# Hand-over of the first two adjacency units between the Scalar, Vector and DMA queues at the start of the safe path

A Trainium2 kernel in raw Bass, reviewed for correctness before it was run.

## The reference

~~~python
import numpy as np
import jax
import jax.numpy as jnp
def _softmax(x, axis=-1):
    return jax.nn.softmax(x, axis=axis)
def _gelu(x):
    return jax.nn.gelu(x, approximate=True)
def _silu(x):
    return jax.nn.silu(x)
def _sigmoid(x):
    return jax.nn.sigmoid(x)
def _layernorm(x, axis=-1, eps=1e-5):
    m = jnp.mean(x, axis=axis, keepdims=True)
    v = jnp.var(x, axis=axis, keepdims=True)
    return (x - m) / jnp.sqrt(v + eps)
def _scatter_add(tgt, idx, src, axis=0):
    return tgt.at[idx].add(src)
def _segment_sum(src, seg, n):
    return jax.ops.segment_sum(src, seg, n)
kernel_name = 'mk_adj_preln_d1_adj_128_b05fe6'
def setup_inputs(seed: int = 0):
    np.random.seed(seed)
    _w = jnp.asarray
    def _rec_inputs():
        import jax
        import jax.numpy as jnp
        _gk = jax.random.key(seed)
        x = -0.000929 + 1 * jax.random.normal(jax.random.fold_in(_gk, 1), (8192, 128), jnp.float32)
        _a = jax.random.bernoulli(jax.random.fold_in(_gk, 2), 0.000488281, (8192, 8192))
        _a = jnp.logical_or(_a, jnp.swapaxes(_a, -1, -2))
        _a = jnp.logical_or(_a, jnp.eye(8192, dtype=bool))
        adj = _a.astype(jnp.int32)
        return x, adj
    x, adj = _rec_inputs()
    def _L0_gnn_setup():
        import jax, jax.numpy as jnp
        import numpy as np
        N = 8192
        IN_F = 128
        OUT_F = 128
        ALPHA = 0.2
        NEG_INF = -9000000000000000.0
        key = jax.random.key(seed)
        k1, k2, k3, k4 = jax.random.split(key, 4)
        h = jax.random.normal(k1, (N, IN_F), dtype=jnp.float32)
        adj = jax.random.randint(k2, (N, N), 0, 2, dtype=jnp.int32)
        W = jax.random.normal(k3, (IN_F, OUT_F), dtype=jnp.float32) * (1.0 / np.sqrt(IN_F))
        limit = 1.414 * np.sqrt(6.0 / (2 * OUT_F + 1))
        a = jax.random.uniform(k4, (2 * OUT_F, 1), dtype=jnp.float32, minval=-limit, maxval=limit)
        return {'h': h, 'adj': adj, 'W': W, 'a': a}
    _L0_gnn_all = _L0_gnn_setup()
    _L0_gnn_in = {k: v for k, v in _L0_gnn_all.items() if k in ('W', 'a', )}
    del _L0_gnn_all
    return {
        "x": x,
        "adj": adj,
        "L0_gnn_W": _L0_gnn_in["W"],
        "L0_gnn_a": _L0_gnn_in["a"],
    }
def reference(x, adj, L0_gnn_W, L0_gnn_a):
    import jax
    import jax.numpy as jnp
    def _L0_gnn_ref(h, adj, W, a):
        import jax, jax.numpy as jnp
        import numpy as np
        N = 8192
        IN_F = 128
        OUT_F = 128
        ALPHA = 0.2
        NEG_INF = -9000000000000000.0
        Wh = h @ W
        a1 = a[:OUT_F, 0]
        a2 = a[OUT_F:, 0]
        s1 = Wh @ a1
        s2 = Wh @ a2
        e = jax.nn.leaky_relu(s1[:, None] + s2[None, :], negative_slope=ALPHA)
        masked = jnp.where(adj > 0, e, NEG_INF)
        attention = jax.nn.softmax(masked, axis=1)
        h_prime = attention @ Wh
        return jax.nn.elu(h_prime)
    h = jnp.maximum(_layernorm(x, axis=-1), 0.0)
    x = x + _L0_gnn_ref(h, adj, L0_gnn_W, L0_gnn_a)
    return x
_drawn_inputs = setup_inputs
def setup_inputs(seed=0):
    import zlib
    import numpy as np
    out = dict(_drawn_inputs(seed))
    spreads = {}
    factors = {}
    for name, (base, spread) in spreads.items():
        noise = np.random.default_rng([zlib.crc32(name.encode()), seed]).standard_normal(out[name].shape)
        drawn = base * np.exp(spread * noise) if base else spread * noise
        out[name] = jnp.asarray(drawn.astype(out[name].dtype))
    for name, factor in factors.items():
        out[name] = (out[name] * factor).astype(out[name].dtype)
    return out
~~~

## The kernel before

This version failed with a data race:

~~~text
RaceCondition: Single-core race (core 0)
WRITE(raw) without proper synchronization with prior op READ(raw) which is Activation instruction #30, but this WRITE is only synchronized with Activation instructions through #29. The current op is SDMA packets on HWDGE queue of SP (qSPDynamicHW) engines 0,1,2,3,4,5,6,7,8,9,10,11,12,13,14,15 (#35 on engine 0).
Prior Instruction I-1889 : ACT Activation wait:S[raw_in0]>=64 out=[dt.uint8@gate_set:[[8192, 128], [256, 16], [1, 128]]] in=[dt.int32@raw_set:[[16384, 128], [256, 16], [1, 128]], 0, 1, 0] func=ActivationFunctionType.Sign  update:S[first_gates]++1
Current Instruction I-100 :  SP DMACopy wait:S[gate_ready]>=1 out=[dt.int32@raw_set:[[16384, 32], [256, 16], [1, 256]]] in=[dt.int32@in_adj_set+2048:[[8192, 128], [2097152, 4], [1, 256]]] queue=qSPDynamicHW mode=Copy oob_is_err=True cce_op=AluOpType.bypass single_packet=False ant_dge_precooked=False  update:S[raw_in0]+=16
~~~

Parts that the change does not touch are left out, as marked.

~~~python
from contextlib import ExitStack
import concourse.bass as bass
from concourse import mybir
ALU = mybir.AluOpType
ACT = mybir.ActivationFunctionType
AX_X = mybir.AxisListType.X
F32 = mybir.dt.float32
BF16 = mybir.dt.bfloat16
I32 = mybir.dt.int32
U8 = mybir.dt.uint8
P = 128
SLOPE = 0.2
MASKED = -9000000000000000.0
LN_EPS = 1e-5
SAFE_SPREAD = 45.0
TINY = 2.0 ** -98
QUAD = 4
SQ = 32
RUN = 256
WORDS = RUN // QUAD
WB = WORDS // SQ
CHUNK = 4 * RUN
STEPS = CHUNK // P
BAND = CHUNK
TILES = BAND // P
UNIT = BAND // 2
BLOCKS = UNIT // SQ
RAW_SLOTS = 4
GATE_SLOTS = 2
WT_SLOTS = 4
GROUP = QUAD
BANK_TILES = 3
def graph_attention(nc, x, adj, w, a, out):
    N, F = x.shape
    NT = N // P
    BANDS = N // BAND
    CHUNKS = N // CHUNK
    UNITS = 2 * CHUNKS
    GROUPS = NT // GROUP
    FD = F + 1
    FE = F + 2
    PAIR = 2 * STEPS
    PAIRS = CHUNKS // 2
    BAND_STEPS = NT
    GATHER = QUAD
    EARLY = 2
    AHEAD = 2
    NORM = float(F) ** 0.5
    assert F == P and BANDS % 2 == 0 and BANDS == CHUNKS and UNITS % RAW_SLOTS == 0 and STEPS % WT_SLOTS == 0
    assert STEPS == 2 * GROUP and TILES == WB * QUAD
    r_rows = nc.dram_tensor("r_rows", (NT, P), F32).ap()
    with ExitStack() as ctx:
        def sb(name, shape, dt=F32):
            return ctx.enter_context(nc.sbuf_tensor(name, shape, dt))
        def sem(name):
            return ctx.enter_context(nc.semaphore(name))
# ... lines 57 to 106 left out
        ps = ctx.enter_context(nc.psum_tensor("ps", [P, 8, 512], F32))
# ... lines 108 to 130 left out
        z_ready, z_turned, r_ready, rt_ready = sem("z_ready"), sem("z_turned"), sem("r_ready"), sem("rt_ready")
        first_gates, first_half, first_turned = sem("first_gates"), sem("first_half"), sem("first_turned")
        gate_ready, turned_ready = sem("gate_ready"), sem("turned_ready")
        weights_ready, weights_used = sem("weights_ready"), sem("weights_used")
# ... lines 135 to 228 left out
                    for t in range(TILES):
                        sp.wait_ge(g_adj_free, k * TILES + (t + 1))
                        for group in range(4):
                            sp.dma_start(adj_rows[group * SQ:(group + 1) * SQ, :],
                                         adj_tiles[group, t // QUAD, t % QUAD][:, bass.ds(k, 1), :]
                                         .rearrange("y k j -> y (k j)")).then_inc(g_adj, 16)
            with sp.If(safe(sp)):
                safe_path()
                sp.nop()
            with sp.Else():
                general_path()
                sp.nop()
            sp.nop()
        @block.gpsimd
        def _(pool):
            links = [0]
            def link(ins):
                links[0] += 1
                ins.then_inc(pool_chain, 1)
                pool.wait_ge(pool_chain, links[0])
            link(nc.gpsimd.memset(identf[:, :], 0.0))
            nc.gpsimd.affine_select(out=identf[:, :], in_=identf[:, :], compare_op=ALU.not_equal, fill=1.0,
                                    base=0, pattern=[[-1, P]], channel_multiplier=1).then_inc(consts, 1)
            nc.gpsimd.memset(ones[:, :], 1.0).then_inc(consts, 1)
            nc.gpsimd.memset(tiny[:, :], TINY).then_inc(consts, 1)
            nc.gpsimd.memset(mean_rows[:, :, :], 0.0).then_inc(consts, 1)
            def normalise(n, odd):
                row = [P, GROUP, F]
                t = slice((2 * n + odd) * GROUP, (2 * n + odd + 1) * GROUP)
                to = xn[n % 2][:, odd * GROUP:(odd + 1) * GROUP, :]
                link(nc.gpsimd.tensor_tensor(to, xs[:, t, :], mean[:, t].unsqueeze(2).to_broadcast(row), ALU.subtract))
                nc.gpsimd.tensor_tensor(to, to, scale[:, t].unsqueeze(2).to_broadcast(row), ALU.mult).then_inc(xn_pool, 1)
            for n in range(EARLY):
                pool.wait_ge(norm_ready, n + 1)
                normalise(n, 1)
            def late_variances(n):
                pool.wait_ge(stats_done, 2 * n + 2)
                part = slice(n * STEPS, (n + 1) * STEPS)
                even, odd = stats[:, part, 0:3], stats[:, part, 3:6]
                nc.gpsimd.tensor_tensor(late_dif[:, :], even[:, :, 1], odd[:, :, 1], ALU.subtract)
                nc.gpsimd.tensor_tensor(late_var[:, :], even[:, :, 2], odd[:, :, 2], ALU.add)
                link(nc.gpsimd.tensor_tensor(late_total[:, :], even[:, :, 1], odd[:, :, 1], ALU.add))
                link(nc.gpsimd.tensor_tensor(late_dif[:, :], late_dif[:, :], late_dif[:, :], ALU.mult))
                link(nc.gpsimd.tensor_scalar(late_dif[:, :], late_dif[:, :], F / 4, F * LN_EPS, ALU.mult, ALU.add))
                nc.gpsimd.tensor_tensor(late_var[:, :], late_var[:, :], late_dif[:, :], ALU.add).then_inc(late_ready, 1)
                r = scale[:, part]
                pool.wait_ge(seed_ready, n - EARLY + 1)
                for k in range(3):
                    of = seed[:, :].bitcast(F32) if k == 0 else r
                    link(nc.gpsimd.tensor_tensor(root[:, :], of, of, ALU.mult))
                    link(nc.gpsimd.tensor_tensor(root[:, :], root[:, :], late_var[:, :], ALU.mult))
                    link(nc.gpsimd.tensor_scalar(root[:, :], root[:, :], -0.5, 1.5, ALU.mult, ALU.add))
                    link(nc.gpsimd.tensor_tensor(r, of, root[:, :], ALU.mult))
                link(nc.gpsimd.tensor_tensor(root[:, :], late_total[:, :], r, ALU.mult))
                link(nc.gpsimd.tensor_scalar(shift[:, part], root[:, :], -0.5, None, ALU.mult))
                pool.sem_inc(norm_ready, 1)
            late_variances(EARLY)
            link(nc.gpsimd.tensor_scalar(mean[:, EARLY * STEPS:(EARLY + 1) * STEPS], late_total[:, :], 0.5, None, ALU.mult))
            pool.wait_ge(xt_ready, 2)
            normalise(EARLY, 0)
            normalise(EARLY, 1)
            for n in range(EARLY + 1, CHUNKS):
                late_variances(n)
            base = links[0]
            def general_path():
                LINKS = 3
                pool.sem_inc(g_hacc_free, 2)
                def finish_tile(k, t):
                    done = [0]
                    tile = k * TILES + t
                    half = t % 2
                    def chained(ins):
                        done[0] += 1
                        ins.then_inc(pool_chain, 1)
                        pool.wait_ge(pool_chain, tile * LINKS + (base + done[0]))
                    pool.wait_ge(g_rden, tile + 1)
                    chained(nc.gpsimd.tensor_tensor(g_hp, g_hacc[half][:, 0:F], rden[:, half, 0, 0:1].to_broadcast([P, F]),
                                                    ALU.mult))
                    pool.sem_inc(g_hacc_free, 1)
                    nc.gpsimd.tensor_scalar(g_n, g_hp, 0.0, None, ALU.min).then_inc(g_neg, 1)
                    chained(nc.gpsimd.tensor_scalar(g_hp, g_hp, 0.0, -1.0, ALU.max, ALU.add))
                    if not isinstance(k, int) or t >= 2:
                        pool.wait_ge(g_stored[half], k * (TILES // 2 * 64) + t // 2 * 64)
                    chained(nc.gpsimd.tensor_tensor(
                        g_o[half], g_hp, xs[:, bass.ds(tile, 1), :].rearrange("p t f -> p (t f)"), ALU.add))
                    pool.wait_ge(g_exp, tile + 1)
                    nc.gpsimd.tensor_tensor(g_o[half], g_o[half], g_n, ALU.add).then_inc(g_out, 1)
                    pool.wait_ge(g_out, tile + 1)
                    for group in range(4):
                        part = slice(group * SQ, (group + 1) * SQ)
                        rows = out_runs[group][:, bass.ds(k, 1), t // QUAD, (t % QUAD) * F:(t % QUAD + 1) * F]
                        pool.dma_start(rows.rearrange("y k f -> y (k f)"), g_o[half][part, :])\
                            .then_inc(g_stored[half], 16)
                for t in range(TILES):
                    finish_tile(0, t)
                with pool.Fori(1, BANDS) as k:
                    for t in range(TILES):
                        finish_tile(k, t)
                for half in range(2):
                    pool.wait_ge(g_stored[half], NT // 2 * 64)
            with pool.If(safe(pool)):
                pool.nop()
            with pool.Else():
                general_path()
                pool.nop()
            pool.nop()
        @block.scalar
        def _(act):
            for k in range(EARLY + AHEAD):
                for group in (2, 3):
                    load_x(act, k, group)
            for u in range(2):
                load_unit(act, 0, u, (2, 3))
            def normalise(n, odd):
                if odd == 0:
                    act.wait_ge(norm_ready, n + 1)
                    if n >= 2:
                        act.wait_ge(xt_ready, 2 * n - 2)
                for u in range(GROUP):
                    t = (2 * n + odd) * GROUP + u
                    ins = nc.scalar.activation(xn[n % 2][:, odd * GROUP + u, :], xs[:, t, :], ACT.Identity,
                                               bias=shift[:, t:t + 1], scale=scale[:, t:t + 1])
                ins.then_inc(xn_act, 1)
            def relu(g):
                act.wait_ge(xt_ready, g + 1)
                if g >= 2:
                    act.wait_ge(wh_done, g - 1)
                nc.scalar.activation(ht[:, g % 2, :], ps[:, xt_bank(g), :], ACT.Relu, scale=NORM,
                                     accum_out=hsum[:, g:g + 1]).then_inc(ht_ready, 1)
            def pairs(columns):
                return columns.rearrange("p (b t) -> p b t", b=2)
            def source_factors(g):
                act.wait_ge(wh_done, g + 1)
                act.wait_ge(bias_ready, 1)
                tiles = slice(g * GROUP, (g + 1) * GROUP)
                s2 = product_banks(g)[:, :, F::FE]
                nc.scalar.activation(pairs(wh[:, tiles, F]), s2, ACT.Exp, bias=bias[:, 0:1], scale=SLOPE)
                nc.scalar.activation(pairs(beta[:, tiles]), s2, ACT.Exp, bias=bias[:, 1:2], scale=1.0 - SLOPE)\
                    .then_inc(d_ready, 1)
            def deviations(n):
                act.wait_ge(var_ready, n + 1)
                part = slice(n * STEPS, (n + 1) * STEPS)
                nc.scalar.activation(scale[:, part], var[:, :], ACT.Sqrt).then_inc(std_ready, 1)
            deviations(0)
            act.wait_ge(norms_done, 1)
            nc.scalar.activation(bound[:, :], ps[:, 1, 0:2], ACT.Sqrt, scale=float(F)).then_inc(bound_ready, 1)
            normalise(0, 0)
            deviations(1)
            relu(0)
            relu(1)
            normalise(1, 0)
            def safe_path():
                def form_gates(band, u):
                    turn = u // RAW_SLOTS + 1
                    act.wait_ge(raw_in[u % RAW_SLOTS], band * (UNITS // RAW_SLOTS * 64) + turn * 64)
                    if not isinstance(band, int) or band * UNITS + u >= GATE_SLOTS:
                        act.wait_ge(turned_ready, band * UNITS + (u - GATE_SLOTS + 1))
                    nc.scalar.activation(gate[:, u % GATE_SLOTS, :, :], raw[:, u % RAW_SLOTS, :, :], ACT.Sign)\
                        .then_inc(gate_ready, 1)
                def load_next(band, u):
                    act.wait_ge(gate_ready, band * UNITS + (u + 1))
                    ahead = u + RAW_SLOTS
                    load_unit(act, band + ahead // UNITS, ahead % UNITS, (2, 3))
                def exp_rows(band):
                    act.wait_ge(z_turned, band + 1)
                    nc.scalar.activation(rbc[:, band, :].rearrange("p (b i) -> p b i", b=2), zps[band], ACT.Exp,
                                         scale=SLOPE - 1.0).then_inc(r_ready, 1)
                def store_rows():
                    act.wait_ge(z_turned, 3)
                    nc.scalar.activation(rt[0:NT, :], ps[0:NT, 6, 0:P], ACT.Exp, scale=SLOPE - 1.0).then_inc(rt_ready, 1)
                    act.wait_ge(rt_ready, 1)
                    act.dma_start(r_rows, rt[0:NT, :]).then_inc(r_stored, 16)
                def take_sums(band, half):
                    act.wait_ge(rden_ready, band + 1)
                    if not isinstance(band, int) or band >= 1:
                        act.wait_ge(out_ready, band)
                    for t in range(TILES):
                        rows, columns = slice(t * F, (t + 1) * F), acc[half][:, t // BANK_TILES, t % BANK_TILES, 0:F]
                        by = rden[:, half, t // BANK_TILES, t % BANK_TILES:t % BANK_TILES + 1]
                        nc.scalar.activation(hbuf[:, rows], columns, ACT.Copy, scale=by)
                        ins = nc.scalar.activation(ebuf[:, rows], columns, ACT.Exp, scale=by)
                    ins.then_inc(sums_taken, 1)
                def first_words(u, k, ready):
                    act.wait_ge(raw_in[u], 64)
                    words = slice(k * P, (k + 1) * P)
                    nc.scalar.activation(gate[:, u, :, words], raw[:, u, :, words], ACT.Sign).then_inc(ready, 1)
                def load_ahead(u):
                    ahead = u + AHEAD
                    if ahead >= RAW_SLOTS:
                        act.wait_ge(gate_ready, ahead - RAW_SLOTS + 1)
                    load_unit(act, ahead // UNITS, ahead % UNITS, (2, 3))
                def first_band():
                    source_factors(0)
                    source_factors(1)
                    first_words(0, 0, first_gates)
                    load_ahead(0)
                    relu(2)
                    relu(3)
                    exp_rows(0)
                    first_words(1, 0, first_gates)
                    act.wait_ge(first_half, 1)
                    act.sem_inc(gate_ready, 1)
                    first_words(1, 1, gate_ready)
                    load_ahead(1)
                    source_factors(2)
                    source_factors(3)
                    relu(4)
                    for u in range(2, UNITS):
                        form_gates(0, u)
                        if u < UNITS - 1:
                            load_ahead(u)
                        n = u // 2
                        if u == 3:
                            relu(5)
                        if u == 4:
                            exp_rows(1)
                        if u % 2 == 0 and u >= 6:
                            relu(2 * n)
                        if u % 2 == 1 and u >= 7:
                            relu(2 * n + 1)
                        if u % 2 == 0 and u >= 6:
                            source_factors(2 * n - 2)
                            source_factors(2 * n - 1)
                        if u % 2 == 0 and 4 <= u <= 12:
                            normalise(n + 1, 0)
                            normalise(n + 1, 1)
                        if u == UNITS - 2:
                            load_ahead(u + 1)
                        if u == UNITS - 1:
                            load_ahead(u + 1)
                            load_ahead(u + 2)
                def band_of_gates(band, half, last=False):
                    for u in range(UNITS):
                        form_gates(band, u)
                        if isinstance(band, int) and band == 1:
                            if u == 0:
                                source_factors(GROUPS - 2)
                                source_factors(GROUPS - 1)
                            if u == 3:
                                store_rows()
                        if u + RAW_SLOTS < UNITS or not last:
                            load_next(band, u)
                        if u == 6:
                            take_sums(band - 1, 1 - half)
                first_band()
                band_of_gates(1, 1)
                with act.Fori(1, BANDS // 2 - 1) as pair:
                    for half in range(2):
                        band_of_gates(pair * 2 + half, half)
                band_of_gates(BANDS - 2, 0)
                band_of_gates(BANDS - 1, 1, last=True)
                for h in range(2):
                    act.wait_ge(last_sums, h + 1)
                    columns = slice(h * UNIT, (h + 1) * UNIT)
                    nc.scalar.activation(ebuf[:, columns], hbuf[:, columns], ACT.Exp).then_inc(last_exp, 1)
                for h in range(2):
                    act.wait_ge(last_ready, h + 1)
                    for group in (2, 3):
                        part = slice(group * SQ, (group + 1) * SQ)
                        act.dma_start(out_runs[group][:, BANDS - 1, h, :], obuf[part, h * UNIT:(h + 1) * UNIT])\
                            .then_inc(out_done, 16)
            def general_path():
                for u in range(2, RAW_SLOTS):
                    load_unit(act, 0, u, (2, 3))
                for n in range(1, CHUNKS):
                    if n > EARLY:
                        normalise(n, 0)
                        normalise(n, 1)
                    relu(2 * n)
                    relu(2 * n + 1)
                def tile_of_rows(tile, half):
                    act.wait_ge(g_scores, tile + 1)
                    act.wait_ge(g_hacc_free, tile + 1)
                    nc.scalar.activation(scores, scores, ACT.Exp, bias=nmax[:, 0:1],
                                         accum_out=g_hacc[half][:, F:FD]).then_inc(g_probs, 1)
                    act.wait_ge(g_used, tile * (NT // GATHER) + (NT // GATHER + WT_SLOTS))
                    nc.scalar.copy(g_hacc[half][:, 0:F], acc[half][:, 0, 0, 0:F]).then_inc(g_sums, 1)
                    act.wait_ge(g_neg, tile + 1)
                    nc.scalar.activation(g_n, g_n, ACT.Exp).then_inc(g_exp, 1)
                act.sem_inc(g_sums, 2)
                with act.Fori(0, NT // 2) as pair:
                    for half in range(2):
                        tile_of_rows(pair * 2 + half, half)
            with act.If(safe(act)):
                safe_path()
                act.nop()
            with act.Else():
                general_path()
                act.nop()
            act.nop()
        @block.vector
        def _(dve):
            links = [0]
            def link(ins):
                links[0] += 1
                ins.then_inc(dve_chain, 1)
                dve.wait_ge(dve_chain, links[0])
            def statistics(n, part):
                dve.wait_ge(x_in[n], 64)
                for u in range(part * GROUP, (part + 1) * GROUP):
                    t = n * STEPS + u
                    ins = nc.vector.bn_stats(stats[:, t, :], xs[:, t, :])
                ins.then_inc(stats_done, 1)
            def variances(n):
                dve.wait_ge(stats_done, 2 * n + 2)
                part = slice(n * STEPS, (n + 1) * STEPS)
                even, odd = stats[:, part, 0:3], stats[:, part, 3:6]
                nc.vector.tensor_tensor(dif[:, :], even[:, :, 1], odd[:, :, 1], ALU.subtract)
                nc.vector.tensor_tensor(var[:, :], even[:, :, 2], odd[:, :, 2], ALU.add)
                link(nc.vector.tensor_tensor(total[:, :], even[:, :, 1], odd[:, :, 1], ALU.add))
                nc.vector.tensor_scalar(mean[:, part], total[:, :], 0.5, None, ALU.mult)
                link(nc.vector.scalar_tensor_tensor(dif[:, :], dif[:, :], F / 4, dif[:, :], ALU.mult, ALU.mult))
                nc.vector.scalar_tensor_tensor(var[:, :], var[:, :], F * LN_EPS, dif[:, :], ALU.add, ALU.add)\
                    .then_inc(var_ready, 1)
            def deviations(n):
                part = slice(n * STEPS, (n + 1) * STEPS)
                dve.wait_ge(std_ready, n + 1)
                link(nc.vector.reciprocal(scale[:, part], scale[:, part]))
                link(nc.vector.scalar_tensor_tensor(shift[:, part], total[:, :], -0.5, scale[:, part], ALU.mult, ALU.mult))
                dve.sem_inc(norm_ready, 1)
            def seeds(n):
                dve.wait_ge(late_ready, n - EARLY + 1)
                link(nc.vector.tensor_scalar(seed[:, :], late_var[:, :].bitcast(I32), 1, None, ALU.arith_shift_right))
                nc.vector.tensor_scalar(seed[:, :], seed[:, :], -1, 0x5F3759DF, ALU.mult, ALU.add).then_inc(seed_ready, 1)
            dve.wait_ge(wt_turned, 1)
            nc.vector.tensor_copy(wt[:, :], ps[:, 4, 0:P]).then_inc(wt_ready, 1)
            for part in range(2):
                statistics(0, part)
            variances(0)
            dve.wait_ge(wa_done, 1)
            link(nc.vector.tensor_copy(wext[:, F:FE], ps[:, 5, 0:2]))
            dve.sem_inc(wa_ready, 1)
            v = wext[:, F:FD]
            nc.vector.scalar_tensor_tensor(squares[:, 0:1], v, 0.0, v, ALU.max, ALU.mult)
            nc.vector.scalar_tensor_tensor(squares[:, 1:2], v, 0.0, v, ALU.min, ALU.mult).then_inc(squares_ready, 1)
            deviations(0)
            for part in range(2):
                statistics(1, part)
            variances(1)
            dve.wait_ge(bound_ready, 1)
            nc.vector.tensor_scalar(bias[:, 0:1], bound[:, 0:1], -SLOPE, None, ALU.mult)
            nc.vector.tensor_scalar(bias[:, 1:2], bound[:, 0:1], SLOPE - 1.0, None, ALU.mult).then_inc(bias_ready, 1)
            link(nc.vector.tensor_tensor(spread[:, :], bound[:, 0:1], bound[:, 1:2], ALU.add))
            nc.vector.tensor_scalar(flag[:, :], spread[:, :], SAFE_SPREAD, None, ALU.is_le).then_inc(flag_ready, 1)
            deviations(1)
            for n in range(EARLY, EARLY + 2):
                for part in range(2):
                    statistics(n, part)
            common = links[0]
            def safe_path():
                def take_products(g):
                    dve.wait_ge(d_ready, g + 1)
                    tiles = slice(g * GROUP, (g + 1) * GROUP)
                    source = product_banks(g).rearrange("p b (t f) -> p b t f", f=FE)
                    to = wh[:, tiles, :].rearrange("p (b t) f -> p b t f", b=2)
                    nc.vector.tensor_tensor(to[:, :, :, 0:F], source[:, :, :, 0:F],
                                            to[:, :, :, F:FD].to_broadcast([P, 2, 2, F]), ALU.mult)
                    nc.vector.tensor_copy(to[:, :, :, FD], source[:, :, :, FD]).then_inc(wh_ready, 1)
                def z_of_tiles(first, count, groups):
                    dve.wait_ge(wh_ready, groups)
                    part = slice(first, first + count)
                    nc.vector.tensor_scalar(zcol[:, part], wh[:, part, FD], bound[:, 0:1], 0.0, ALU.add, ALU.max)\
                        .then_inc(z_ready, 1)
                def sum_of_rows():
                    dve.wait_ge(ht_ready, GROUPS)
                    link(nc.vector.tensor_reduce(htot[:, :], hsum[:, :], AX_X, ALU.add))
                    nc.vector.tensor_scalar(hmean[:, :], htot[:, 0:1].to_broadcast([P, P]), 1.0 / N, None, ALU.mult)\
                        .then_inc(hmean_ready, 1)
                def mean_in_pieces():
                    dve.wait_ge(mwh_done, 1)
                    link(nc.vector.tensor_copy(mean_wh[:, :], ps[:, 7, 0:F]))
                    link(nc.vector.tensor_copy(piece[:, 0, :], mean_wh[:, :]))
                    link(nc.vector.tensor_tensor(rest[:, 0, :], mean_wh[:, :], piece[:, 0, :], ALU.subtract))
                    link(nc.vector.tensor_copy(piece[:, 1, :], rest[:, 0, :]))
                    link(nc.vector.tensor_tensor(rest[:, 1, :], rest[:, 0, :], piece[:, 1, :], ALU.subtract))
                    nc.vector.tensor_copy(piece[:, 2, :], rest[:, 1, :])
                    link(nc.vector.tensor_scalar(piece[:, 0, :], piece[:, 0, :], identf[:, 0:1], None, ALU.mult))
                    link(nc.vector.scalar_tensor_tensor(piece[:, 1, :], piece[:, 1, :], identf[:, 1:2], piece[:, 0, :],
                                                        ALU.mult, ALU.add))
                    link(nc.vector.scalar_tensor_tensor(piece[:, 2, :], piece[:, 2, :], identf[:, 2:3], piece[:, 1, :],
                                                        ALU.mult, ALU.add))
                    nc.vector.tensor_copy(mean_rows[:, :, 0:F],
                                          piece[:, 2, :].unsqueeze(1).to_broadcast([P, BANK_TILES, F]))
                    nc.vector.tensor_copy(mean_rows[:, :, F], identf[:, 0:1].to_broadcast([P, BANK_TILES]))\
                        .then_inc(mean_rows_ready, 1)
                def turn_unit(slot, chunk, half):
                    words = gate[:, slot, :, :].bitcast(I32).rearrange("p k (w y) -> p w k y", w=WB)
                    return nc.vector.transpose(turned[:, chunk, :, half * UNIT:(half + 1) * UNIT], words)
                def second_words():
                    dve.wait_ge(raw_in[0], 64)
                    words = slice(P, 2 * P)
                    nc.vector.tensor_scalar(gate[:, 0, :, words], raw[:, 0, :, words], 0, None, ALU.is_gt)\
                        .then_inc(first_half, 1)
                def turn_first(k):
                    dve.wait_ge(gate_ready if k == WB - 1 else first_gates, 2)
                    words = gate[:, 1, :, :].bitcast(I32).rearrange("p k (w y) -> p w k y", w=WB)[:, k]
                    nc.vector.transpose(turned[:, 0, k, UNIT:2 * UNIT], words)\
                        .then_inc(turned_ready if k == WB - 1 else first_turned, 1)
                def weigh(band, half, jt, v, chunk):
                    dve.wait_ge(weights_used, band * BAND_STEPS + (jt + 1))
                    nc.vector.scalar_tensor_tensor(
# ... lines 630 to 742 left out
                second_words()
                dve.wait_ge(first_gates, 1)
                dve.wait_ge(first_half, 1)
                turn_unit(0, 0, 0).then_inc(turned_ready, 1)
# ... lines 747 to 755 left out
            def general_path():
# ... lines 757 to 788 left out
                TILE_LINKS = 5
# ... lines 790 to 991 left out
_INS = ["x", "adj", "L0_gnn_W", "L0_gnn_a"]
_OUT = ((8192, 128), "float32")
def kernel(**inputs):
# ... lines 995 to 1000 left out
    for name in _INS:
        v = _np.ascontiguousarray(inputs[name])
        arrays[f"in_{name}"] = v
        args.append(nc.dram_tensor(f"in_{name}", v.shape, _mybir.dt.from_np(v.dtype), kind="ExternalInput").ap())
    shape, dtype = _OUT
    args.append(nc.dram_tensor("out_x", shape, _mybir.dt.from_np(_np.dtype(dtype)), kind="ExternalOutput").ap())
# ... lines 1007 to 1010 left out
~~~

## The change

The kernel is a graph attention layer that streams the adjacency matrix through four raw slots, turns it into byte gates and transposes those into attention weights. To start the first band sooner, units 0 and 1 are gated in halves: ScalarE forms the first words of unit 0, VectorE the second words, and ScalarE both halves of unit 1. ScalarE then publishes unit 0 on `gate_ready` by hand, once its own half and VectorE's half are both complete, so that the loaders may refill raw slot 0.

~~~diff
--- before.py
+++ after.py
@@ -425,8 +425,9 @@
                     relu(2)
                     relu(3)
                     exp_rows(0)
                     first_words(1, 0, first_gates)
+                    act.wait_ge(first_gates, 1)
                     act.wait_ge(first_half, 1)
                     act.sem_inc(gate_ready, 1)
                     first_words(1, 1, gate_ready)
                     load_ahead(1)
~~~

## The check

The check is the build for the chip, then a run in the instruction-level simulator with its race detector on. The run must end, and the outputs must be finite and agree with the reference within bounds. The ways it can end:

A. it passes
B. a data race: two accesses to the same memory (SBUF, PSUM or DRAM) that nothing orders, a PSUM bank conflict among them
C. a semaphore race: a wait that different increments can meet, or an increment or clear that is not ordered with a wait and can change what the wait sees
D. deadlock or hang: instructions wait on each other for ever, whether the build finds the cycle, the simulator stops, or the run times out
E. NaN or inf turns up in an output or on the way
F. wrong values: finite, but they differ from the reference by more than the check allows
G. a read of memory that was never written or still holds another tile's data, or an access out of bounds
H. the build refuses the kernel: no space, an operand or instruction that the hardware rules do not allow, or a check of the builder such as low-precision accumulation
I. the chip stops the program with an error

## The review, before the run

**Raw slot 0, the reported race.** The readers are `first_words(0, 0, first_gates)` on ScalarE (words 0–127) and `second_words()` on VectorE (words 128–255). The writers are the unit 4 loads: SP for groups 0 and 1, ScalarE's queue for groups 2 and 3. Both writers wait for `gate_ready >= 1`.

That first count comes from `act.sem_inc(gate_ready, 1)`, which is a sequencer increment. The Trainium skill (PSUM — Partial Sum Buffer) states that such an increment can fire while earlier engine instructions are still in flight. Before the change only `first_half` guarded it, and that covers VectorE's read alone. This matches the report: ScalarE known through #29, the read being #30.

Now `act.wait_ge(first_gates, 1)` stands in front of the increment. `first_gates` has exactly two increments, from `first_words(0, 0)` and then `first_words(1, 0)`. Both come from ScalarE, which is strict FIFO, so a value of 1 means that #30 has finished. With `first_half >= 1` beside it, both reads precede `gate_ready = 1`. ScalarE's own refill, `load_ahead(2)` with ahead = 4, waits for the same value.

**Raw slot 1.** Unit 5 waits for `gate_ready >= 2`. That count is attached to the activation `first_words(1, 1, gate_ready)`, which is later in the same FIFO than `first_words(1, 0)`. Both reads are covered. From unit 2 on, `form_gates` attaches the increment to the reading instruction.

**Semaphore counts.** `gate_ready` takes 1 from the sequencer, then 2 from an activation dispatched after it, then one per unit, so order and total are as with one increment per unit. `first_gates` has waits at 1 (ScalarE and VectorE) and at 2 (`turn_first(0)`). All are monotone, nothing is cleared, and one engine increments. `raw_in[0]` reaches 64 from four DMAs and cannot pass it until both readers have consumed it.

**Deadlock.** The new wait depends on an instruction earlier in ScalarE's own queue, which needs only `raw_in[0] >= 64`. It adds no edge to another engine. The `first_half` wait was already passed in the failing run, since the SP load got through `gate_ready >= 1`.

**Gate slots.**
- Slot 0: `turn_unit(0, 0, 0)` waits for `first_gates >= 1` and `first_half >= 1`. `form_gates(0, 2)` overwrites after `turned_ready >= 1`. Safe.
- Slot 1: `turn_first(0)` needs `first_gates >= 2` and `turn_first(1)` needs `gate_ready >= 2`. `form_gates(0, 3)` waits for `turned_ready >= 2`. This is safe provided `turn_first(0)` is issued before `turn_first(1)`; the calls are in omitted lines.

**Loads.** `load_ahead` covers units 2 to 19 exactly once: ahead = 2, 3, then 4–16 from u = 2–14, then 17, 18 and 19. Band 1's `load_next` begins at unit 20. No slot is loaded twice or skipped.

**Indices and values.** With WB = 2, the bitcast words of piece k are bytes 128k to 128k+127, the same range that `first_words` writes. `Sign` on 0/1 integers and `is_gt 0` both give 0 or 1 in uint8. No arithmetic changes, and no memory is newly read.

**Groups.** `relu` runs over 0–15 and `source_factors` over 0–15, each once and in order.

**Least trusted place.** The omitted VectorE code that consumes `first_turned` and the halves of `turned` deserves the least trust. The earlier run stopped at the first race, so whatever comes after the unit 4 load may not have been exercised. A missing wait between `turn_first(0)` and the first weighing would show as a second data race. Nothing visible points to one, and the author waits on same-engine results throughout (`link`).

Chances: A 0.79, B 0.10, C 0.03, D 0.03, E 0.01, F 0.02, G 0.01, H 0.01, I 0.00

Forecast: A

## The result

The version passed the check. It also gave the right result on a Trainium2 chip.

## Why

**What was wrong before.** The race report decides this. The write is SP's load into `raw_set`, waiting `S[gate_ready]>=1`. The earlier read is an Activation that waits `S[raw_in0]>=64`, reads 128 of 256 words and updates `first_gates`. In the visible ScalarE code that is `first_words(0, 0, first_gates)`; `first_words(1, 0, first_gates)` waits for `raw_in[1]` instead.

The first count of `gate_ready` comes from `act.sem_inc(gate_ready, 1)`, which stands alone and is attached to no activation. The Trainium skill (PSUM — Partial Sum Buffer) says that a sequencer instruction waits only for earlier instructions to be dispatched, not completed. The one wait directly before the increment was `act.wait_ge(first_half, 1)`, and `first_half` is raised by VectorE's `second_words`. So VectorE's read was covered and ScalarE's own read was not. The report shows that gap: synchronised through #29, while the read is #30.

**Raw slot 0 now.** `act.wait_ge(first_gates, 1)` holds the ScalarE sequencer until an activation has posted that semaphore. Only two do so, `first_words(0, 0, …)` and then `first_words(1, 0, …)`, in that order on one in-order engine. Whether the wait sees 1 or 2, the read of slot 0 is over. With `first_half >= 1`, both halves have been read before `gate_ready` becomes 1. ScalarE's share of the refill, `load_ahead(2)` with `ahead = 4`, waits for the same count.

**Raw slot 1.** A wait for 1 is enough here, although `first_words(1, 0)` may still be running at that moment. Slot 1 is released by `gate_ready >= 2`. That count is attached to `first_words(1, 1, gate_ready)`, a later activation on the same engine.

**Counts and progress.** The number of increments is unchanged: one by hand for unit 0, then one per unit from activations. The new wait depends on an activation already issued in the same queue, so it adds no edge between engines. The version ran to the end.

**Gate slots.** VectorE's first turn waits for `first_gates >= 1` and `first_half >= 1`. `form_gates(0, 2)` and `form_gates(0, 3)` overwrite the two slots after `turned_ready` reaches 1 and 2.

**Slips that would break it (not run).** Placing the wait after the `sem_inc` would leave the release unordered, as before. Issuing `first_words(1, 0)` ahead of `first_words(0, 0)` would let `>= 1` be met by the wrong activation.

**What stays open.** That the order of `turn_first(0)` and `turn_first(1)` is sound, and that TensorE consumes the first band correctly, rests on the pass, since those lines are left out. The failing run reached code that only `safe_path` contains, so `general_path` is not shown to have been exercised.

## On a chip

This version also gave the right result on a Trainium2 chip. By the skill page on PSUM a trailing sequencer increment may fire while an activation is in flight, so a run without the wait might be right or wrong by chance; the earlier version is not shown on a chip.

## The review in hindsight

The forecast was right. The deciding step was to name the kind of increment, "which is a sequencer increment", and then to ask which reads the waits before it covered: "that covers VectorE's read alone". The review then checked that `>= 1` cannot be met by the wrong instruction, since `first_gates` has two increments from one in-order engine, and that slot 1 is released by a later attached count.

Its chief reservation was that code after the first race "may not have been exercised". That was a fair doubt from what could be read; the pass closes it for this run. It marked the order of the two `turn_first` calls as an assumption rather than a fact. No step of the argument turned out wrong.

## What to carry to other kernels

When a buffer is released by a bare semaphore increment rather than one attached to the last reader, list every reader and find a completion wait for each before the increment (a wait or an explicit drain for readers on the engine that does the increment). Program order on one engine does not supply that wait, because the sequencer runs ahead of the datapath. When a wait counts fewer than all the increments that can have been posted to its semaphore by then, check that they complete in a fixed order and that reaching the count implies that the intended instruction has completed.
